# A change to a kernel

A Trainium2 kernel in raw Bass. Each change is traced through the code before it is run; then its result is given, and at the end why.

## The inputs

From the reference program:

~~~python
kernel_name = 'mk_hybrid_d1_jaxref_r8_c2da5f'
~~~

The reference program's inputs, by name, type and shape:

~~~text
L0_attn_a_x: float32 [16, 512, 128]
L0_attn_a_ln0_w: float32 [128]
L0_attn_a_ln0_b: float32 [128]
L0_attn_a_ln1_w: float32 [4, 128]
L0_attn_a_ln1_b: float32 [4, 128]
L0_attn_a_ln2_w: float32 [4, 128]
L0_attn_a_ln2_b: float32 [4, 128]
L0_attn_a_time_decay: float32 [4, 128]
L0_attn_a_time_first: float32 [4, 128]
L0_attn_a_tmk: float32 [4, 128]
L0_attn_a_tmv: float32 [4, 128]
L0_attn_a_tmr: float32 [4, 128]
L0_attn_a_Wk: float32 [4, 128, 128]
L0_attn_a_Wv: float32 [4, 128, 128]
L0_attn_a_Wr: float32 [4, 128, 128]
L0_attn_a_Wo: float32 [4, 128, 128]
L0_attn_a_cmk: float32 [4, 128]
L0_attn_a_cmr: float32 [4, 128]
L0_attn_a_Wck: float32 [4, 512, 128]
L0_attn_a_Wcv: float32 [4, 128, 512]
L0_attn_a_Wcr: float32 [4, 128, 128]
L0_attn_b_w_qkv: float32 [192, 128]
L0_attn_b_w_out: float32 [128, 64]
L0_attn_b_b_out: float32 [128]
L0_ffn_w_gate: float32 [352, 128]
L0_ffn_w_up: float32 [352, 128]
L0_ffn_w_down: float32 [128, 352]
~~~

## The kernel

This version passes the check below. Parts that the changes do not touch are left out, as marked.

~~~python
from contextlib import ExitStack
import concourse.bass as bass
from concourse import mybir
F32 = mybir.dt.float32
U32 = mybir.dt.uint32
I32 = mybir.dt.int32
ALU = mybir.AluOpType
ACT = mybir.ActivationFunctionType
AX = mybir.AxisListType.X
L, NB, T, C, F, I, D = 4, 16, 512, 128, 512, 352, 64
NT = T // 128
NR = L * NB
EPS = 1e-5
JUST_OVER_1 = 1.0 + 2.0 ** -22
SIXTH_UP, LEAST_UP = JUST_OVER_1 / 6.0, JUST_OVER_1 * 1e-12
MAGIC = 1.5 * 2.0 ** 22
STEP, FLOOR = 2.0 ** 22, 1.25 * 2.0 ** 22
LN2 = 0.6931471805599453
SEED = LN2 * 0.5 * (127.0 - 0.048852061236122075)
VERTEX, REST, LEAD = 1.4972871244454433, 0.7471212163971999, 1.0056154043227372
CAP, BIG = 30.0, 3.0e38
WK, WV, WR, WO, WCK, WCR, WCV, NW = 0, 1, 2, 3, 4, 8, 9, 13
# ... lines 23 to 29 stand in the diff
ATT_AT, FFN2_AT = FFN_AT + 16, FFN_AT + 25
TICKS = FFN2_AT + 35
class Waits:
    def __init__(self, engine):
        self.engine, self.seen = engine, {}
    def wait_ge(self, semaphore, value):
        if value > self.seen.get(semaphore, 0):
            self.seen[semaphore] = value
            self.engine.wait_ge(semaphore, value)
class Steps:
    def __init__(self, semaphore):
        self.semaphore, self.n = semaphore, 0
    def next(self):
        self.n += 1
        return self.semaphore, 1
    def so_far(self):
        return self.semaphore, self.n
class Bank:
    def __init__(self, ap):
        self.ap, self.until = ap, (None, 0)
    def hand_over(self, semaphore, value):
        before, self.until = self.until, (semaphore, value)
        return before
def hybrid_program(nc, x_in, weights, vecs, rows, fp4w, qkv, wout, mask, ident, out):
    ctx = ExitStack()
    with ctx:
# ... lines 56 to 73 left out
        W = sb("W", [128, L, NW * 128])
        vec = sb("vec", [128, NV, L])
        ew = sb("ew", [128, L])
        wneg = sb("wneg", [128, L])
        cw, cp, cz = [sb(k, [128, 2, L]) for k in ("cw", "cp", "cz")]
        capt, now = sb("capt", [128, L]), sb("now", [128, L])
        omt = sb("omt", [128, 3, L])
        row = sb("row", [128, 3, 128])
        WG = sb("WG", [128, I])
        WU = sb("WU", [128, I])
        WD = sb("WD", [128, 3, 128])
        wqkv = sb("wqkv", [64, 3, 128])
        AW = sb("AW", [128, 2, 128])
        wo_s = sb("wo_s", [64, 128])
        msk = sb("msk", [128, 128])
        idn = sb("idn", [128, 128])
        mhalf = sb("mhalf", [128, 2 * NT])
        ps = ctx.enter_context(nc.psum_tensor("ps", [128, 8, 512], F32))
        bank = [Bank(ps[:, k, :]) for k in range(8)]
        bT, bK, bV, bO, bF0, bF1, bR, bKV = bank
        pT, pK, pV, pO, pF0, pF1, pR, pKV = [k.ap for k in bank]
        bT2, pT2 = bT, pT
        z1, z2 = ring("z1", 2, [128, T]), ring("z2", 2, [128, T])
        h1 = ring("h1", 2, [128, T + 1])
        sr, p = ring("sr", 3, [128, T]), ring("p", 2, [128, T])
        xv = ring("xv", 2, [128, T])
        pp, aa, bb = [ring(k, 2, [128, T + 1]) for k in ("pp", "aa", "bb")]
        dd, ed, er = ring("d", 2, [128, T]), ring("ed", 2, [128, 2, T]), ring("er", 2, [128, T])
        s1, rv, rc, ag = [ring(k, 2, [128, T]) for k in ("s1", "rv", "rc", "ag")]
        dh1, past = ring("dh1", 2, [128, T]), ring("past", 2, [128, 2, T])
        xt, xk, xc, cr = [ring(k, 2, [128, T]) for k in ("xt", "xk", "xc", "cr")]
        kf = ring("kf", 3, [128, 4, T])
# ... lines 106 to 112 stand in the diff
        pM = ps[:, 6:8, 0:I]
        lent_T, lent_O, lent_V, lent_X, lent_Y, lent_M = {}, {}, {}, {}, {}, {}
        az, ax, av = z2, xc, sr
        WE = big[:, 0:2, :].rearrange("p a (k c) -> p (a k) c", k=4)
        P, PT = [kf[1], big], [kf[2], kf[0]]
        bS, pS, bY, pY = [bF0, bF1, bR, bF0], [pF0, pF1, pR, pF0], [bT, bO, bT, bO], [pT, pO, pT, pO]
        xi = ring("xi", 2, [128, T])
        iz = xi
        xsc = ring("xsc", 2, [128, 2, 32])
        hsc, ham = ring("hsc", 2, [128, 2, 88]), ring("ham", 2, [128, 11, 9])
        wsc = sb("wsc", [128, 2, 70])
        sm = ring("sm", 2, [128, 3, NT])
        n_in, n_1 = Norm("in", 2), Norm("ln1", 3)
        n_2 = Norm("ln2", 3, LN2_LAG, n_1)
        n_f, n_a = Norm("ff", 2), Norm("at", 2)
        x_here = [sem(f"x_here{b}") for b in range(4)] + [sem(f"x_here{4 * b}_on") for b in range(1, 4)]
        w_here = [sem(f"w_here{l}") for l in range(L)]
        small_here, att_here, fp4_here, stored = sem("small_here"), sem("att_here"), sem("fp4_here"), sem("stored")
# ... lines 131 to 146 left out
        cr_mm, cr_done, kv_mm, gate_done, x_done = [sem(k) for k in ("cr_mm", "cr", "kv_mm", "gate", "x")]
        q_steps, q_y, q_xq, q_turned, wg_done, wu_done, wd_done = [sem(k) for k in (
            "q_steps", "q_y", "q_xq", "q_turned", "wg", "wu", "wd")]
        aw_mm, aw_done = sem("aw_mm"), sem("aw")
# ... lines 151 to 159 left out
        sim_mm, msk_done, amax_done, ap_done, ari_done, p_turned, pt_done, pv_mm, a_x = [sem(k) for k in (
            "sim_mm", "msk", "amax", "ap", "ari", "p_turned", "pt", "pv_mm", "a_x")]
# ... lines 162 to 166 left out
        w_of = lambda r, k: W[:, r // NB, k * 128:(k + 1) * 128]
        v_of = lambda r, k: vec[:, k, r // NB:r // NB + 1]
        col = lambda a, r: a[:, r // NB:r // NB + 1]
        halves = lambda a, k: a[:, k * 2 * I:(k + 1) * 2 * I]
# ... lines 171 to 178 left out
        def vector():
            e = nc.vector
            w = Waits(e)
            def stats(g, n, src):
                w.wait_ge(g.nr, n + g.lag - g.size + 1)
                for k in range(NT // 2):
                    last = e.bn_stats(g.of(g.st, n)[:, 2 * k:2 * k + 2, :].rearrange("p a s -> p (a s)"),
                                      src[:, k * 256:(k + 1) * 256].rearrange("p (a c) -> p c a", a=2))
                last.then_inc(g.stats, 1)
            def prepare_vectors():
                w.wait_ge(small_here, 48)
                e.tensor_scalar(omt[:, :, :], vec[:, TMK:TMR + 1, :], -1.0, 1.0, ALU.mult, ALU.add).then_inc(vecs_done, 1)
                e.tensor_scalar(capt[:, :], vec[:, TF, :], -1.0, CAP, ALU.mult, ALU.add).then_inc(capt_done, 1)
                e.tensor_tensor(cw[:, :, :], vec[:, CMK:CMR + 1, :], vec[:, LN2W:LN2W + 1, :].to_broadcast([128, 2, L]), ALU.mult).then_inc(vecs_done, 1)
                e.tensor_tensor(cp[:, :, :], vec[:, CMK:CMR + 1, :], vec[:, LN2B:LN2B + 1, :].to_broadcast([128, 2, L]), ALU.mult).then_inc(vecs_done, 1)
                w.wait_ge(vecs_done, 3)
                e.tensor_tensor(cz[:, :, :], vec[:, LN2W:LN2W + 1, :].to_broadcast([128, 2, L]), cw[:, :, :], ALU.subtract).then_inc(vecs_done, 1)
                w.wait_ge(ew_done, 1)
                e.tensor_scalar(wneg[:, :], ew[:, :], -1.0, None, ALU.mult).then_inc(vecs_done, 1)
                w.wait_ge(capt_done, 1)
# ... lines 199 to 206 stand in the diff
                e.tensor_scalar(wk(WO), wk(WO), 0.5 * LEAD, None, ALU.mult).then_inc(w_mixed, 1)
                e.tensor_scalar(wk(WCV, 4), wk(WCV, 4), 0.5, None, ALU.mult).then_inc(w_mixed, 1)
                if l == 0:
                    w.wait_ge(vecs_done, 1)
                    for k, (matrix, mix) in enumerate(((WK, TMK), (WV, TMV), (WR, TMR))):
                        e.tensor_scalar(WE[:, 2 * k, :], wk(matrix), vec[:, mix, 0:1], None, ALU.mult)
                        e.tensor_scalar(WE[:, 2 * k + 1, :], wk(matrix), omt[:, mix - TMK, 0:1], None, ALU.mult).then_inc(we_done, 1)
            def block_max(am, values):
                return e.tensor_reduce(am, values, AX, ALU.max, apply_absolute_value=True)
            def block_scale(s, am):
                return e.tensor_scalar(s, am, SIXTH_UP, LEAST_UP, ALU.mult, ALU.max)
            def weights_scales(u):
                if u == 0:
                    w.wait_ge(fp4_here, 16)
                    am, s = [wsc[:, k, :] for k in range(2)]
                    block_max(am, blocks(qw)).then_inc(q_steps, 1)
                    w.wait_ge(q_steps, 1)
                    block_scale(s, am).then_inc(q_steps, 1)
                    w.wait_ge(q_steps, 2)
                    e.reciprocal(am, s).then_inc(q_steps, 1)
# ... lines 227 to 234 stand in the diff
                    w.wait_ge(q_steps, 5)
                    e.tensor_tensor(qt, qw, qm, ALU.add).then_inc(q_steps, 1)
                    w.wait_ge(q_steps, 6)
                    e.tensor_tensor(qt, qt, qm, ALU.subtract).then_inc(q_steps, 1)
            def init_stats(b):
                if 0 <= b < NB:
                    w.wait_ge(x_here[b if b < 4 else 3 + b // 4], 16 if b < 4 else 64)
                    stats(n_in, b, X[b])
            def init_affine(b):
                if 0 <= b < NB:
                    w.wait_ge(small_here, 48)
                    w.wait_ge(n_in.z, b + 1)
                    e.tensor_tensor(by_tok(iz[b % 2]), by_tok(iz[b % 2]), to_toks(0), ALU.mult).then_inc(in_x, 1)
                    w.wait_ge(in_x, 2 * b + 1)
                    e.tensor_tensor(by_tok(X[b]), by_tok(iz[b % 2]), to_toks(1), ALU.add).then_inc(in_x, 1)
# ... lines 250 to 310 left out
            def scan_bb(r):
                if 0 <= r < NR:
# ... lines 313 to 315 left out
                    e.tensor_tensor_scan(bb[r % 2][:, 1:T + 1], pT[:, :], ed[r % 2][:, 1, :], 0.0,
                                         ALU.mult, ALU.add).then_inc(bb_done, 1)
            def scan_aa(r):
                if 0 <= r < NR:
# ... lines 320 to 322 left out
                    e.tensor_tensor_scan(aa[r % 2][:, 1:T + 1], pT[:, :], s1[r % 2][:, :], 0.0,
# ... lines 324 to 352 left out
            def mix_r(r):
                if 0 <= r < NR:
                    w.wait_ge(cr_mm, r - 1)
# ... lines 356 to 359 left out
            def gate(r):
                if 0 <= r < NR:
                    w.wait_ge(cr_done, r + 1)
                    w.wait_ge(kv_mm, r + 1)
# ... lines 364 to 378 left out
                    block_scale(xsc[n % 2][:, 1, :], xsc[n % 2][:, 0, :]).then_inc(fx_s, 1)
            def fx_inverse(n):
                if n in range(2 * NB):
                    w.wait_ge(fx_s, n + 1)
                    e.reciprocal(xsc[n % 2][:, 0, :], xsc[n % 2][:, 1, :]).then_inc(fx_ri, 1)
            def fx_add(n):
                if n in range(2 * NB):
                    w.wait_ge(fx_m, n + 1)
                    e.scalar_tensor_tensor(out=fz[n % 3][:, 0:T], in0=pX[:, :], scalar=FLOOR, in1=fz[n % 3][:, 0:T],
                                           op0=ALU.max, op1=ALU.subtract).then_inc(fx_t, 1)
            def fx_sub(n):
                if n in range(2 * NB):
                    w.wait_ge(fx_t, n + 1)
                    e.scalar_tensor_tensor(out=fz[n % 3][:, 0:T], in0=pX[:, :], scalar=FLOOR, in1=fz[n % 3][:, 0:T],
                                           op0=ALU.max, op1=ALU.subtract).then_inc(fx_q, 1)
# ... lines 394 to 400 stand in the diff
                    e.tensor_tensor(hh[n % 3][:, j * I:(j + 1) * I], th[i % 2][:, 0:I], pU[j % 2][:, 0:I],
                                    ALU.mult).then_inc(hu_done, 1)
            def fh_max(n):
                if n in range(2 * NB):
                    w.wait_ge(hu_done, NT * n + NT)
                    w.wait_ge(fh_s, n - 1)
                    block_max(ham[n % 2][:, :, 0:8], hh[n % 3].rearrange("p (a k b) -> p a k b", a=11, b=16)).then_inc(fh_am, 1)
            def fh_scale(n):
                if n in range(2 * NB):
                    w.wait_ge(fh_xq[1], n - 1)
                    w.wait_ge(fh_am, n + 1)
                    block_scale(hsc[n % 2][:, 1, :].rearrange("p (a k) -> p a k", a=11), ham[n % 2][:, :, 0:8]).then_inc(fh_s, 1)
            def fh_inverse(n):
                if n in range(2 * NB):
                    w.wait_ge(fh_y[1], n - 1)
# ... lines 416 to 431 left out
            def a_mask(n, i):
                if n in range(NB):
                    last = chunk(pS[i], i)
                    w.wait_ge(att_here, 48)
                    w.wait_ge(sim_mm, NT * n + i + 1)
                    e.tensor_tensor(last, last, msk[:, :], ALU.add).then_inc(msk_done, 1)
# ... lines 438 to 447 left out
            def a_add(n):
                if n in range(NB):
# ... lines 450 to 452 left out
                    for j in range(NT):
                        last = e.scalar_tensor_tensor(
                            out=chunk(X[n], j), in0=chunk(pKV, j), scalar=sm[n % 2][:, 0, j:j + 1], in1=chunk(X[n], j),
                            op0=ALU.mult, op1=ALU.add)
                    last.then_inc(a_x, 1)
            prepare_vectors()
            for t in range(TICKS):
# ... lines 460 to 477 left out
                sub_d(t - 5)
                bn2(t - 8)
                rwkv(t - 7)
                fx_max(ffn_job(t - 2))
                a_bn(att_job(t - 2))
                init_stats(t)
                a_add(att_job(t - 7))
                fx_add(ffn_job(t - 3))
                mul_up(ffn_job(t - 5), 1)
                fx_sub(ffn_job(t - 3))
                variances(t - 2)
                mix_t(t - 4)
                fh_add(ffn_job(t - 6), 0)
                init_affine(t - 1)
                mul_up(ffn_job(t - 5), 2)
# ... lines 493 to 506 stand in the diff
                mul_rv(t - 5)
                mul_s1(t - 5)
                fh_inverse(ffn_job(t - 5))
                a_mask(att_job(t - 5), 0)
        def gpsimd():
            e = nc.gpsimd
            w, own = Waits(e), Steps(sem("gpsimd_steps"))
            def constants():
                e.memset(mhalf[:, :], -0.5).then_inc(consts, 1)
                for bufs, value in ((h1, 0.0), (pp, -1e38), (aa, 0.0), (bb, 0.0)):
                    for k in bufs:
                        e.memset(k[:, 0:1], value).then_inc(consts, 1)
            def roots(rs, st, done, scale=1.0, eps=EPS):
                k = st.shape[1]
                w.wait_ge(consts, PADS)
                e.tensor_scalar(rs[:, 2, :], st[:, :, 2], scale / 128.0, eps, ALU.mult, ALU.add).then_inc(*own.next())
# ... lines 523 to 526 left out
                e.tensor_tensor(rs[:, 1, :], rs[:, 1, :], rs[:, 0, :], ALU.mult).then_inc(done, 1)
            def rsqrt(g, n, scale=1.0, eps=EPS):
                w.wait_ge(g.z, n - g.size + 1)
                w.wait_ge(g.stats, n + 1)
                roots(g.of(g.rs, n), g.of(g.st, n), g.nr, scale, eps)
# ... lines 532 to 534 left out
            def weights_divided(u):
                if u == 0:
                    w.wait_ge(q_steps, 3)
                    e.tensor_tensor(blocks(qw), blocks(qw), spread(wsc[:, 0, :], NQ // 16), ALU.mult).then_inc(q_y, 1)
            def weights_scaled(u):
                if u == 0:
                    w.wait_ge(q_steps, 7)
                    e.tensor_tensor(blocks(qw), blocks(qt), spread(wsc[:, 1, :], NQ // 16), ALU.mult).then_inc(q_xq, 1)
# ... lines 543 to 551 left out
            def normalise(g, n, src, dst, parts, done):
                rs = g.of(g.rs, n)
                w.wait_ge(g.nr, n + g.lag + 1)
                for j in range(parts, NT):
                    last = e.tensor_scalar(chunk(dst, j), chunk(src, j), rs[:, 0, j:j + 1], rs[:, 1, j:j + 1], ALU.mult, ALU.add)
                last.then_inc(done, 1)
# ... lines 558 to 628 left out
                    e.tensor_tensor(h, h, spread(hsc[n % 2][:, 0, k * 44:(k + 1) * 44], 44), ALU.mult).then_inc(fh_y[k], 1)
            def fh_scaled(n, k):
                if n in range(2 * NB):
                    w.wait_ge(fh_q[k], n + 1)
                    h = blocks(halves(hh[n % 3], k))
                    e.tensor_tensor(h, h, spread(hsc[n % 2][:, 1, k * 44:(k + 1) * 44], 44), ALU.mult).then_inc(fh_xq[k], 1)
            def a_rsqrt(n):
                if n in range(NB):
                    rsqrt(n_a, n)
            def add_bias(n):
                if n in range(NB):
                    w.wait_ge(n_a.z, n + 1)
                    e.tensor_tensor(by_tok(X[n]), by_tok(X[n]), to_toks(2), ALU.add).then_inc(a_bias, 1)
            constants()
            for t in range(TICKS):
# ... lines 644 to 650 stand in the diff
                add_bias(att_job(t - 8))
                add_num(t - 8)
                fx_scaled(ffn_job(t - 6))
                fx_divided(ffn_job(t - 5))
                fh_divided(ffn_job(t - 8), 0)
                fh_scaled(ffn_job(t - 9), 1)
                add_den(t - 8)
                add_xb(t - 14)
                first_past(t - 11)
                arg_r(t - 7)
                rsqrts(t - 4)
                norm1_rest(t - 4)
                norm2_rest(t - 10)
# ... lines 664 to 670 stand in the diff
            def normalise(g, n, src, dst, parts=NT):
                rs = g.of(g.rs, n)
                w.wait_ge(g.nr, n + g.lag + 1)
                for j in range(parts):
                    last = e.activation(chunk(dst, j), chunk(src, j), ACT.Identity, bias=rs[:, 1, j:j + 1],
                                        scale=rs[:, 0, j:j + 1])
                last.then_inc(g.z, 1)
# ... lines 678 to 702 stand in the diff
                    normalise(n_1, r, X[r % NB], z1[r % 2], 2)
            def keep_h1(r):
                if 0 <= r < NR:
                    w.wait_ge(consts, PADS)
                    for early_use in (k_done, v_mm, r_mm):
                        w.wait_ge(early_use, min(r - 1, EARLY))
                    w.wait_ge(dh1_done, r - 1 - EARLY)
                    w.wait_ge(xt_done, r - 1 - EARLY)
                    w.wait_ge(xr_done, r - 1 - EARLY)
                    w.wait_ge(xv_done, r - 1 - EARLY)
                    w.wait_ge(turned1, r + 1)
                    e.activation(h1[r % 2][:, 1:T + 1], pT[:, :], ACT.Identity, bias=v_of(r, LN1B),
                                 scale=v_of(r, LN1W)).then_inc(h1_done, 1)
            def tanh_r(r):
                if 0 <= r < NR:
                    w.wait_ge(*lent_V[r])
                    w.wait_ge(r_mm, r + 1)
                    e.activation(pV[:, :], pR[:, :], ACT.Tanh, scale=0.5).then_inc(sr_done, 1)
            def args(r):
                if 0 <= r < NR:
# ... lines 723 to 727 left out
                    e.activation(ed[r % 2][:, 1, :], dd[r % 2][:, :], ACT.Relu, scale=-1.0).then_inc(args_done, 1)
            def exp_d(r):
                if 0 <= r < NR:
                    w.wait_ge(*lent_T[r])
                    w.wait_ge(args_done, r + 1)
                    e.activation(pT[:, :], ed[r % 2][:, 0, :], ACT.Exp, scale=-1.0).then_inc(ed_done, 1)
            def exp_k(r):
                if 0 <= r < NR:
                    w.wait_ge(args_done, r + 1)
                    e.activation(ed[r % 2][:, 1, :], ed[r % 2][:, 1, :], ACT.Exp, scale=-1.0).then_inc(ek_done, 1)
# ... lines 738 to 742 left out
            def seeds(r):
                if 0 <= r < NR:
# ... lines 745 to 748 left out
                    e.activation(rc[r % 2][:, :], rc[r % 2][:, :].bitcast(I32), ACT.Exp, bias=SEED,
                                 scale=-LN2 / 2.0 ** 24).then_inc(seed_done, 1)
# ... lines 751 to 759 left out
            def keep_past(r):
                if 0 <= r < NR:
# ... lines 762 to 764 left out
                    for k in range(2):
                        last = e.activation(past[r % 2][:, k, 1:T], pT2[:, 0:T - 1], ACT.Identity, bias=v_of(r, LN2B),
                                            scale=cz[:, k, r // NB:r // NB + 1])
                    last.then_inc(past_done, 1)
            def relu(r, f):
                if 0 <= r < NR:
                    w.wait_ge(kv_mm, r - 2)
# ... lines 772 to 779 left out
            def tanh_c(r):
                if 0 <= r < NR:
                    w.wait_ge(x_done, r - 1)
                    w.wait_ge(cr_mm, r + 1)
                    e.activation(cr[r % 2][:, :], pR[:, :], ACT.Tanh, scale=0.5).then_inc(cr_done, 1)
# ... lines 785 to 793 left out
            def keep_fx(n):
                if n in range(2 * NB):
# ... lines 796 to 799 left out
                    e.activation(fx[n % 2][:, :], pT[:, :], ACT.Copy).then_inc(fx_done, 1)
            def silu(n, j):
                if n in range(2 * NB):
# ... lines 803 to 806 left out
                    e.activation(th[i % 2][:, 0:I], pG[j % 2][:, 0:I], ACT.Silu).then_inc(silu_done, 1)
            def fx_magic(n):
                if n in range(2 * NB):
                    w.wait_ge(*lent_X[n])
                    w.wait_ge(fx_y, n + 1)
                    e.activation(pX[:, :], fz[n % 3][:, 0:T], ACT.Abs, scale=STEP).then_inc(fx_m, 1)
            def fh_magic(n, k):
                if n in range(2 * NB):
# ... lines 815 to 817 left out
                    e.activation(pM, by_two(halves(hh[n % 3], k)), ACT.Abs, scale=STEP).then_inc(fh_m[k], 1)
            def keep_hq(n, i):
                if n in range(2 * NB):
                    o, k = KC[i]
                    w.wait_ge(kv_mm, NR)
# ... lines 823 to 826 left out
                    e.activation(hq[n % 2][i][0:k, :], (pT, pO, pV)[i][0:k, :], ACT.Copy).then_inc(hq_done[i], 1)
            def put_x(n):
                if n in range(2 * NB):
                    w.wait_ge(*lent_Y[n])
                    w.wait_ge(a_x if n >= NB else f_res, n % NB + 1)
                    e.activation(pX[:, :], X[n % NB][:, :], ACT.Copy).then_inc(fx_x, 1)
            def keep_x(n):
                if n in range(2 * NB):
                    w.wait_ge(down_mm, n + 1)
                    e.activation(X[n % NB][:, :], pX[:, :], ACT.Copy).then_inc(f_x, 1)
# ... lines 837 to 841 left out
            def keep_ax(n):
                if n in range(NB):
                    w.wait_ge(cr_mm, NR)
# ... lines 845 to 847 left out
                    e.activation(ax[n % 2][:, :], pT[:, :], ACT.Copy).then_inc(ax_done, 1)
            def keep_ag(n):
                if n in range(NB):
                    w.wait_ge(sim_mm, NT * n - NT)
                    w.wait_ge(ag_mm, n + 1)
                    e.activation(ag[n % 2][:, :], pK[:, :], ACT.Copy, scale=0.125).then_inc(ag_done, 1)
            def keep_av(n):
                if n in range(NB):
# ... lines 856 to 858 left out
                    e.activation(av[n % 3][:, :], pV[:, :], ACT.Copy).then_inc(av_done, 1)
            def a_exp(n, i):
                if n in range(NB):
                    size, s = (i + 1) * 128, sm[n % 2]
                    w.wait_ge(kv_mm, NR)
# ... lines 864 to 867 left out
            def keep_pt(n, j):
                if n in range(NB):
                    w.wait_ge(pv_mm, n - 1)
                    w.wait_ge(p_turned, NT * n + j + 1)
                    e.activation(PT[n % 2][:, j, j * 128:T], pY[j][:, j * 128:T], ACT.Copy).then_inc(pt_done, 1)
            prepare_vectors()
            for t in range(TICKS):
                square(t - 12, 1)
                args(t - 6)
                tanh_c(t - 11)
                silu(ffn_job(t - 5), 0)
                fh_magic(ffn_job(t - 7), 1)
                seeds(t - 7)
                keep_hq(ffn_job(t - 8), 1)
                f_z(ffn_job(t - 2))
                keep_h1(t - 4)
                exp_r(t - 6)
                exp_k(t - 6)
                exp_d(t - 6)
                relu(t - 11, 2)
                keep_x(ffn_job(t - 9))
                relu(t - 11, 3)
                keep_pt(att_job(t - 7), 0)
# ... lines 891 to 897 stand in the diff
                keep_pt(att_job(t - 7), 3)
                keep_ag(att_job(t - 5))
                a_exp(att_job(t - 6), 1)
                tanh_r(t - 6)
                a_exp(att_job(t - 6), 2)
                keep_ax(att_job(t - 4))
                keep_hq(ffn_job(t - 8), 2)
                a_exp(att_job(t - 6), 3)
                fx_magic(ffn_job(t - 3))
                norm1(t - 3)
                silu(ffn_job(t - 5), 1)
                fh_magic(ffn_job(t - 6), 0)
                silu(ffn_job(t - 5), 2)
                init_z(t - 1)
                keep_fx(ffn_job(t - 4))
                square_1(t - 7)
                put_x(ffn_job(t - 8))
                silu(ffn_job(t - 5), 3)
                relu(t - 10, 0)
                a_z(att_job(t - 3))
                keep_hq(ffn_job(t - 7), 0)
                keep_past(t - 9)
                relu(t - 10, 1)
        def tensor():
            e = nc.tensor
            w = Waits(e)
            def turn(dst, src, done):
# ... lines 925 to 950 stand in the diff
                    w.wait_ge(*bT.hand_over(h1_done, r + 1))
                    w.wait_ge(n_1.z, r + 1)
                    w.wait_ge(z1_rest, r + 1)
                    turn(pT, z1[r % 2], turned1)
            def keys(r):
                if 0 <= r < NR:
                    w.wait_ge(*bK.hand_over(d_done, r + 1))
                    w.wait_ge(w_here[r // NB], 16)
                    if r < EARLY:
                        w.wait_ge(we_done, 1)
                        w.wait_ge(h1_done, r + 1)
                        e.matmul(pK[:, :], WE[:, 0, :], h1[r % 2][:, 1:T + 1], start=True, stop=False)
                        e.matmul(pK[:, :], WE[:, 1, :], h1[r % 2][:, 0:T], start=False, stop=True).then_inc(k_done, 1)
                    else:
                        w.wait_ge(xt_done, r + 1 - EARLY)
                        e.matmul(pK[:, :], w_of(r, WK), xt[r % 2][:, :], start=True, stop=True).then_inc(k_done, 1)
            def values(r):
                if 0 <= r < NR:
                    w.wait_ge(*bV.hand_over(s1_done, r + 1))
                    w.wait_ge(w_here[r // NB], 16)
# ... lines 971 to 978 left out
            def receptance(r):
                if 0 <= r < NR:
                    w.wait_ge(*bR.hand_over(sr_done, r + 1))
# ... lines 982 to 989 left out
            def lend_T(r):
                if 0 <= r < NR:
                    lent_T[r] = bT.hand_over(aa_done, r + 1)
            def lend_V(r):
                if 0 <= r < NR:
                    lent_V[r] = bV.hand_over(p_done, r + 1)
            def lend_O(r):
                if 0 <= r < NR:
                    lent_O[r] = bO.hand_over(rwkv_done, r + 1)
            def output(r):
                if 0 <= r < NR:
                    w.wait_ge(*bO.hand_over(xa_done, r + 1))
                    w.wait_ge(rwkv_done, r + 1)
                    w.wait_ge(w_mixed, W_OPS * (r // NB + 1))
                    for j in range(NT):
                        last = e.matmul(chunk(pO, j), chunk(rc[r % 2], j), w_of(r, WO), start=True, stop=True)
                    last.then_inc(wo_mm, 1)
            def turn2(r):
                if 0 <= r < NR:
                    w.wait_ge(*bT2.hand_over(xm_done, 2 * r + 2))
# ... lines 1010 to 1012 left out
            def ff_keys(r, f):
                if 0 <= r < NR:
                    w.wait_ge(xm_done, 2 * r + 1)
                    w.wait_ge(*(bF0, bF1)[f % 2].hand_over(relu_done[f], r + 1))
                    e.matmul((pF0, pF1)[f % 2][:, :], w_of(r, WCK + f), xk[r % 2][:, :], start=True, stop=True).then_inc(kf_mm[f], 1)
            def ff_gate(r):
                if 0 <= r < NR:
                    w.wait_ge(*bR.hand_over(cr_done, r + 1))
                    w.wait_ge(xm_done, 2 * r + 2)
                    for j in range(NT):
                        last = e.matmul(chunk(pR, j), chunk(xc[r % 2], j), w_of(r, WCR), start=True, stop=True)
                    last.then_inc(cr_mm, 1)
            def ff_values(r, half):
                if 0 <= r < NR:
                    if half == 0:
                        w.wait_ge(*bKV.hand_over(gate_done, r + 1))
                    w.wait_ge(sq_done[half], r + 1)
                    w.wait_ge(w_mixed, W_OPS * (r // NB + 1))
                    for f in (2 * half, 2 * half + 1):
                        for j in range(NT):
                            last = e.matmul(chunk(pKV, j), kf[r % 3][:, f, j * 128:(j + 1) * 128], w_of(r, WCV + f),
                                            start=f == 0 and j == 0, stop=f == 3, skip_group_check=True)
                    if half:
                        last.then_inc(kv_mm, 1)
            def f_turn(n):
                if n in range(2 * NB):
                    w.wait_ge(*bT.hand_over(fx_done, n + 1))
                    w.wait_ge(fx_xq, n + 1)
                    turn(pT, fz[n % 3], f_turned)
            def lend_X(n):
                if n in range(2 * NB):
                    lent_X[n] = bX.hand_over(fx_q, n + 1)
            def lend_Y(n):
                if n in range(2 * NB):
                    lent_Y[n] = bX.hand_over(f_x, n + 1)
            def lend_M(n, k):
                if n in range(2 * NB):
                    lent_M[n, k] = bR.hand_over(fh_q[k], n + 1), bKV.hand_over(fh_q[k], n + 1)
            def f_gate(n, j):
                if n in range(2 * NB):
                    w.wait_ge(wg_done, 1)
                    w.wait_ge(*bG[j % 2].hand_over(silu_done, NT * n + j + 1))
                    w.wait_ge(fx_done, n + 1)
                    e.matmul(pG[j % 2][:, 0:I], chunk(fx[n % 2], j), WG[:, :], start=True, stop=True).then_inc(g_mm, 1)
            def f_up(n, j):
                if n in range(2 * NB):
                    w.wait_ge(wu_done, 1)
                    w.wait_ge(*bU[j % 2].hand_over(hu_done, NT * n + j + 1))
                    w.wait_ge(fx_done, n + 1)
                    e.matmul(pU[j % 2][:, 0:I], chunk(fx[n % 2], j), WU[:, :], start=True, stop=True).then_inc(u_mm, 1)
            def h_turn(n, i):
                if n in range(2 * NB):
                    o, k = KC[i]
                    w.wait_ge(*(bT, bO, bV)[i].hand_over(hq_done[i], n + 1))
                    w.wait_ge(fh_xq[0], n + 1)
                    w.wait_ge(fh_xq[1], n + 1)
                    for j in range(NT):
                        last = e.transpose((pT, pO, pV)[i][0:k, j * 128:(j + 1) * 128],
                                           hh[n % 3][:, j * I + o:j * I + o + k], idn[:, :])
                    last.then_inc(h_turned[i], 1)
            def down(n):
                if n in range(2 * NB):
                    w.wait_ge(fx_x, n + 1)
                    w.wait_ge(wd_done, 1)
                    for i in range(3):
                        w.wait_ge(hq_done[i], n + 1)
                    for j in range(NT):
                        for i, (o, k) in enumerate(KC):
                            last = e.matmul(chunk(pX, j), hq[n % 2][i][0:k, j * 128:(j + 1) * 128], WD[0:k, i, :],
                                            start=False, stop=i == 2, skip_group_check=True)
                    last.then_inc(down_mm, 1)
            def a_turn(n):
                if n in range(NB):
                    w.wait_ge(*bT.hand_over(ax_done, n + 1))
                    w.wait_ge(n_a.z, n + 1)
                    turn(pT, az[n % 2], a_turned)
            def a_keys(n):
                if n in range(NB):
                    w.wait_ge(aw_done, 1)
                    w.wait_ge(*bK.hand_over(ag_done, n + 1))
                    w.wait_ge(ax_done, n + 1)
                    e.matmul(pK[:, :], AW[:, 0, :], ax[n % 2][:, :], start=True, stop=True).then_inc(ag_mm, 1)
            def a_values(n):
                if n in range(NB):
                    w.wait_ge(aw_done, 1)
                    w.wait_ge(*bV.hand_over(av_done, n + 1))
                    w.wait_ge(ax_done, n + 1)
                    for j in range(NT):
                        last = e.matmul(chunk(pV, j), chunk(ax[n % 2], j), AW[:, 1, :], start=True, stop=True)
                    last.then_inc(av_mm, 1)
            def similarity(n, i):
                if n in range(NB):
                    size = (i + 1) * 128
                    w.wait_ge(*bS[i].hand_over(ap_done, NT * n + i + 1))
# ... lines 1107 to 1109 left out
            def p_turn(n, j):
                if n in range(NB):
                    w.wait_ge(*bY[j].hand_over(pt_done, NT * n + j + 1))
                    w.wait_ge(ap_done, NT * n + NT)
                    for i in range(j, NT):
                        last = e.transpose(chunk(pY[j], i), P[n % 2][:, i, j * 128:(j + 1) * 128], idn[:, :])
                    last.then_inc(p_turned, 1)
            def p_values(n):
                if n in range(NB):
                    w.wait_ge(*bKV.hand_over(a_x, n + 1))
                    w.wait_ge(av_done, n + 1)
                    w.wait_ge(pt_done, NT * n + NT)
                    for i in range(NT):
                        for j in range(i + 1):
                            last = e.matmul(chunk(pKV, i), PT[n % 2][:, j, i * 128:(i + 1) * 128], chunk(av[n % 3], j),
                                            start=j == 0, stop=j == i)
                    last.then_inc(pv_mm, 1)
            for t in range(TICKS):
# ... lines 1128 to 1134 stand in the diff
                f_gate(ffn_job(t - 6), 2)
                ff_keys(t - 11, 1)
                lend_V(t - 7)
                f_turn(ffn_job(t - 5))
                f_gate(ffn_job(t - 6), 3)
                lend_M(ffn_job(t - 7), 0)
                lend_Y(ffn_job(t - 9))
                f_up(ffn_job(t - 6), 2)
                f_up(ffn_job(t - 6), 3)
                turn2(t - 10)
                ff_gate(t - 11)
                h_turn(ffn_job(t - 8), 0)
                f_gate(ffn_job(t - 5), 0)
                ff_values(t - 12, 0)
                h_turn(ffn_job(t - 8), 1)
# ... lines 1150 to 1163 left out
                ff_values(t - 12, 1)
                lend_M(ffn_job(t - 7), 1)
                similarity(att_job(t - 6), 2)
                p_turn(att_job(t - 7), 3)
                similarity(att_job(t - 6), 3)
                a_turn(att_job(t - 4))
                h_turn(ffn_job(t - 8), 2)
                f_up(ffn_job(t - 5), 0)
                p_values(att_job(t - 7))
                receptance(t - 6)
        def sync():
            e = nc.sync
            w = Waits(e)
            for b in range(NB):
                e.dma_start(by_tok(X[b]), x_in[b].rearrange("(j p) c -> p j c", p=128)).then_inc(x_here[b if b < 4 else 3 + b // 4], 16)
# ... lines 1179 to 1191 stand in the diff
                e.dma_start(by_tok(xi[n % 2]), x_in[n].rearrange("(j p) c -> p j c", p=128)).then_inc(xi_here[n % 2], 16)
            for n in range(NB):
                w.wait_ge(f_x, NB + n + 1)
                e.dma_start(out[n].rearrange("(j p) c -> p j c", p=128), by_tok(X[n])).then_inc(stored, 16)
            w.wait_ge(stored, 16 * NB)
        tensor()
        vector()
        gpsimd()
        scalar()
        sync()
def kernel(**inputs):
    import numpy as np
    import concourse.bacc as bacc
    from concourse.bass_utils import run_bass_kernel_spmd
    g = {k: np.asarray(v) for k, v in inputs.items()}
    a = lambda n: g["L0_attn_a_" + n]
    t = lambda n: np.swapaxes(a(n), 1, 2)
    wcv = t("Wcv").reshape(L, 4, 128, C).transpose(0, 2, 1, 3).reshape(L, 128, 4 * C)
    weights = np.concatenate([t("Wk"), t("Wv"), t("Wr"), t("Wo"), t("Wck"), t("Wcr"), wcv], axis=2).transpose(1, 0, 2)
# ... lines 1211 to 1213 left out
    def chunks(w):
        p = np.zeros((384, 128), w.dtype)
        p[:I] = w
        return p.reshape(3, 128, 128).transpose(1, 0, 2).reshape(128, 384)
    fp4w = np.concatenate([chunks(g["L0_ffn_w_gate"]), chunks(g["L0_ffn_w_up"]), g["L0_ffn_w_down"]], axis=1)
    mask = np.where(np.tril(np.ones((128, 128), bool)), np.float32(0), np.float32(-1e30)).astype(np.float32)
    arrays = {
        "x_in": g["L0_attn_a_x"], "weights": weights, "vecs": vecs, "rows": rows, "fp4w": fp4w,
        "qkv": g["L0_attn_b_w_qkv"].reshape(3, D, C).transpose(1, 0, 2), "wout": g["L0_attn_b_w_out"].T, "mask": mask,
# ... lines 1223 to 1231 left out
~~~

## The check

Each version is built for the chip and then run in the instruction-level simulator with its race detector on. The run must end, and the outputs must be finite and agree with the reference within bounds. A version can fail by a data race, a semaphore race, a deadlock, NaN or inf, wrong values, a read of memory that it has not written, or a refusal by the build. The simulator fills memory that was never written with NaN and refuses most reads of bytes that still belong to an earlier tile.

## Change 1, to the kernel above

~~~diff
--- before.py
+++ after.py
@@ -23,7 +23,7 @@
 LN1W, LN1B, LN2W, LN2B, TD, TF, TMK, TMV, TMR, CMK, CMR, NV = range(12)
 Q_G, Q_U, Q_D, NQ = 0, 384, 768, 1120
 KC = [(0, 128), (128, 128), (256, 96)]
-Q_AT = 58
+PREPARE_AT = (0, 12, 18, 26)
 FFN_AT = NR + 5
 LN2_LAG = 6
 EARLY = 10
@@ -106,7 +106,7 @@
         big = sb("big", [128, 4, T])
         Wl = [W[:, l, :] for l in range(L)]
         hh = [Wl[k][:, 0:NT * I] for k in range(3)]
-        qw, qm, qt = Wl[0][:, 0:NQ], Wl[1][:, 0:NQ], Wl[2][:, 0:NQ]
+        qw, qm, qt = Wl[1][:, 0:NQ], Wl[2][:, 0:NQ], Wl[3][:, 0:NQ]
         hq = [[Wl[3][:, k * T:(k + 1) * T] for k in range(3)], [ed[0][:, 0, :], ed[0][:, 1, :], ed[1][:, 0, :]]]
         fz, fx, th = z1 + [h1[0][:, 0:T]], dd, er
         bX, pX, bG, pG, bU, pU = bK, pK, [bV, bF0], [pV, pF0], [bO, bF1], [pO, pF1]
@@ -199,8 +199,8 @@
                 e.tensor_tensor(capt[:, :], capt[:, :], ew[:, :], ALU.add).then_inc(vecs_done, 1)
                 e.tensor_tensor(now[:, :], vec[:, TF, :], ew[:, :], ALU.subtract).then_inc(vecs_done, 1)
             def prepare(u):
-                if u in (0, 4, 8, 12):
-                    prepare_layer(u // 4)
+                if u in PREPARE_AT:
+                    prepare_layer(PREPARE_AT.index(u))
             def prepare_layer(l):
                 wk = lambda k, n=1: W[:, l, k * 128:(k + n) * 128]
                 w.wait_ge(w_here[l], 16)
@@ -227,8 +227,6 @@
             def weights_rounded(u):
                 if u == 0:
                     w.wait_ge(q_y, 1)
-                    w.wait_ge(kv_mm, 3 * NB)
-                    w.wait_ge(cr_mm, 3 * NB)
                     e.tensor_scalar(qm.bitcast(U32), qw.bitcast(U32), 0x7F800000, None, ALU.bitwise_and).then_inc(q_steps, 1)
                     w.wait_ge(q_steps, 4)
                     e.tensor_scalar(qm, qm, 1.0, MAGIC, ALU.max, ALU.mult).then_inc(q_steps, 1)
@@ -394,7 +392,6 @@
             def mul_up(n, j):
                 if n in range(2 * NB):
                     i = NT * n + j
-                    w.wait_ge(q_turned, 3)
                     w.wait_ge(h_turned[2], n - 2)
                     w.wait_ge(u_mm, i + 1)
                     w.wait_ge(silu_done, i + 1)
@@ -493,14 +490,14 @@
                 fx_scale(ffn_job(t - 2))
                 mul_up(ffn_job(t - 5), 3)
                 fh_sub(ffn_job(t - 6), 0)
-                weights_scales(t - Q_AT + 4)
+                weights_scales(t - 2)
                 fh_max(ffn_job(t - 5))
                 mix_k(t - 9)
                 mix_rt(t - 5)
                 mix_v(t - 5)
                 fx_inverse(ffn_job(t - 2))
                 prepare(t - 2)
-                weights_rounded(t - Q_AT - 3)
+                weights_rounded(t - 4)
                 fh_scale(ffn_job(t - 5))
                 mix_r(t - 9)
                 fh_add(ffn_job(t - 6), 1)
@@ -644,7 +641,7 @@
                 sub_dh1(t - 6)
                 add_res(ffn_job(t + 4))
                 mul_y(t - 9)
-                weights_divided(t - Q_AT - 2)
+                weights_divided(t - 5)
                 a_rsqrt(att_job(t - 5))
                 fh_scaled(ffn_job(t - 9), 0)
                 scaled_p(t - 9)
@@ -664,7 +661,7 @@
                 init_rsqrt(t - 2)
                 fh_divided(ffn_job(t - 8), 1)
                 f_rsqrt(ffn_job(t - 2))
-                weights_scaled(t - Q_AT - 5)
+                weights_scaled(t - 8)
         def scalar():
             e = nc.scalar
             w = Waits(e)
@@ -678,25 +675,23 @@
             def prepare_vectors():
                 w.wait_ge(small_here, 48)
                 e.activation(ew[:, :], vec[:, TD, :], ACT.Exp).then_inc(ew_done, 1)
-            def weights_kept():
-                for n, (dst, scale, done) in enumerate(((WG, 1.0, wg_done), (WU, 1.0, wu_done))):
+            def weights_kept(u, n):
+                if u == 0:
                     w.wait_ge(q_turned, n + 1)
-                    e.activation(dst[:, :], pT[:, 0:I], ACT.Copy, scale=scale).then_inc(done, 1)
-                w.wait_ge(q_turned, 3)
-                for n, (o, k) in enumerate(KC):
-                    last = e.activation(WD[0:k, n, :], pT[0:k, o:o + 128], ACT.Copy)
-                last.then_inc(wd_done, 1)
-            def folded_kept():
-                w.wait_ge(aw_mm, 1)
-                e.activation(AW[:, :, :], pT[:, 0:256].rearrange("p (a b) -> p a b", a=2), ACT.Copy).then_inc(aw_done, 1)
+                    if n < 2:
+                        e.activation((WG, WU)[n][:, :], pT[:, 0:I], ACT.Copy).then_inc((wg_done, wu_done)[n], 1)
+                    else:
+                        for m, (o, k) in enumerate(KC):
+                            last = e.activation(WD[0:k, m, :], pT[0:k, o:o + 128], ACT.Copy)
+                        last.then_inc(wd_done, 1)
+            def folded_kept(u):
+                if u == 0:
+                    w.wait_ge(aw_mm, 1)
+                    e.activation(AW[:, :, :], pT[:, 0:256].rearrange("p (a b) -> p a b", a=2), ACT.Copy).then_inc(aw_done, 1)
             def init_z(b):
                 if 0 <= b < NB:
                     w.wait_ge(in_x, 2 * b - 2)
                     normalise(n_in, b, X[b], iz[b % 2])
-            def weights_out(u):
-                if u == 0:
-                    weights_kept()
-                    folded_kept()
             def norm1(r):
                 if 0 <= r < NR:
                     w.wait_ge(turned1, r - 1)
@@ -891,7 +886,10 @@
                 keep_pt(att_job(t - 7), 1)
                 a_exp(att_job(t - 6), 0)
                 keep_av(att_job(t - 6))
-                weights_out(t - Q_AT - 15)
+                weights_kept(t - 9, 0)
+                weights_kept(t - 10, 1)
+                weights_kept(t - 11, 2)
+                folded_kept(t - 5)
                 norm2(t - 9)
                 square(t - 11, 0)
                 keep_pt(att_job(t - 7), 2)
@@ -925,26 +923,23 @@
                 for j in range(NT):
                     last = e.transpose(chunk(dst, j), chunk(src, j), idn[:, :])
                 last.then_inc(done, 1)
-            def weights_turned():
-                w.wait_ge(q_xq, 1)
-                for n, (off, done) in enumerate(((Q_G, wg_done), (Q_U, wu_done))):
-                    w.wait_ge(*bT.hand_over(done, 1))
+            def weights_turned(u, n):
+                if u == 0:
+                    w.wait_ge(q_xq, 1)
+                    w.wait_ge(*bT.hand_over((wg_done, wu_done, wd_done)[n], 1))
+                    off = (Q_G, Q_U, Q_D)[n]
                     for o, k in KC:
-                        last = e.transpose(pT[:, o:o + k], qw[0:k, off + o:off + o + 128], idn[0:k, 0:k])
+                        if n < 2:
+                            last = e.transpose(pT[:, o:o + k], qw[0:k, off + o:off + o + 128], idn[0:k, 0:k])
+                        else:
+                            last = e.transpose(pT[0:k, o:o + 128], qw[:, off + o:off + o + k], idn[:, :])
                     last.then_inc(q_turned, 1)
-                w.wait_ge(*bT.hand_over(wd_done, 1))
-                for o, k in KC:
-                    last = e.transpose(pT[0:k, o:o + 128], qw[:, Q_D + o:Q_D + o + k], idn[:, :])
-                last.then_inc(q_turned, 1)
-            def folded():
-                w.wait_ge(att_here, 48)
-                w.wait_ge(*bT.hand_over(aw_done, 1))
-                e.matmul(pT[:, 0:128], wqkv[:, 0, :], wqkv[:, 1, :], start=True, stop=True)
-                e.matmul(pT[:, 128:256], wqkv[:, 2, :], wo_s[:, :], start=True, stop=True).then_inc(aw_mm, 1)
-            def weights_in(u):
+            def folded(u):
                 if u == 0:
-                    weights_turned()
-                    folded()
+                    w.wait_ge(att_here, 48)
+                    w.wait_ge(*bT.hand_over(aw_done, 1))
+                    e.matmul(pT[:, 0:128], wqkv[:, 0, :], wqkv[:, 1, :], start=True, stop=True)
+                    e.matmul(pT[:, 128:256], wqkv[:, 2, :], wo_s[:, :], start=True, stop=True).then_inc(aw_mm, 1)
             def turn1(r):
                 if 0 <= r < NR:
                     w.wait_ge(small_here, 48)
@@ -1128,7 +1123,10 @@
                 lend_T(t - 7)
                 f_gate(ffn_job(t - 6), 1)
                 keys(t - 6)
-                weights_in(t - Q_AT - 16)
+                weights_turned(t - 9, 0)
+                weights_turned(t - 10, 1)
+                weights_turned(t - 11, 2)
+                folded(t - 5)
                 ff_keys(t - 11, 0)
                 f_up(ffn_job(t - 6), 1)
                 lend_X(ffn_job(t - 4))
@@ -1179,13 +1177,16 @@
                 if b == 0:
                     for d, s in ((vec[:, :, :], vecs), (row[:, :, :], rows), (idn[:, :], ident)):
                         e.dma_start(d, s).then_inc(small_here, 16)
-                if b % 4 == 1:
-                    e.dma_start(W[:, b // 4, :], weights[:, b // 4, :]).then_inc(w_here[b // 4], 16)
-            for d, s in ((wqkv[:, :, :], qkv), (wo_s[:, :], wout), (msk[:, :], mask)):
-                e.dma_start(d, s).then_inc(att_here, 16)
-            w.wait_ge(kv_mm, NB)
-            w.wait_ge(cr_mm, NB)
-            e.dma_start(qw, fp4w).then_inc(fp4_here, 16)
+                if b == 1:
+                    e.dma_start(W[:, 0, :], weights[:, 0, :]).then_inc(w_here[0], 16)
+                if b == 2:
+                    for d, s in ((wqkv[:, :, :], qkv), (wo_s[:, :], wout), (msk[:, :], mask)):
+                        e.dma_start(d, s).then_inc(att_here, 16)
+                if b == 3:
+                    e.dma_start(qw, fp4w).then_inc(fp4_here, 16)
+            w.wait_ge(q_turned, 3)
+            for l in range(1, L):
+                e.dma_start(W[:, l, :], weights[:, l, :]).then_inc(w_here[l], 16)
             for n in range(NB):
                 w.wait_ge(in_x, 2 * NB)
                 w.wait_ge(f_res, n - 1)
~~~

### Trace

1. Hunks in order.
 - `Q_AT` is replaced by `PREPARE_AT = (0, 12, 18, 26)`.
 - `qw, qm, qt` move from `Wl[0..2]` to `Wl[1..3]`, columns 0:1120.
 - `prepare` runs layers 1 to 3 at vector ticks 14, 20 and 28 (it was 6, 10, 14).
 - `weights_rounded` loses its waits on `kv_mm` and `cr_mm` at `3 * NB`; `mul_up` loses `q_turned, 3`.
 - Vector calls: `weights_scales(t - 2)`, `weights_rounded(t - 4)`. Gpsimd: `weights_divided(t - 5)`, `weights_scaled(t - 8)`.
 - Scalar: `weights_kept` is split over ticks 9, 10, 11; `folded_kept` runs at tick 5. These read bank `pT`.
 - Tensor: `weights_turned` is split over ticks 9, 10, 11; `folded` runs at tick 5. These hand over `bT`.
 - Sync: W layer 0 loads at b=1, the attention arrays at b=2, `fp4w` at b=3; layers 1 to 3 load after `q_turned >= 3`.

2. Does a late weight load overwrite staging data in use? `qw` gets `fp4w` (384+384+352 = 1120 columns). `weights_divided` and `weights_scaled` rewrite it, and the last readers are the transposes that count `q_turned` to 3. `qm` and `qt` are finished before `q_steps` 7 and `q_xq` 1, on which those transposes wait. Sync's `w.wait_ge(q_turned, 3)` therefore orders all three layer loads behind every staging access.

3. Are the removed `kv_mm` and `cr_mm` waits still needed in `weights_rounded`? They protected `Wl[1]` and `Wl[2]` as live weights of earlier layers. Staging now precedes those loads, so there is no earlier reader.

4. Does `mul_up` still have order against layers 0 to 2, whose bytes become `hh`? With `FFN_AT = NR + 5 = 69` the FFN jobs come after most of the RWKV rows. On the same vector queue, `gate(r)` waits `kv_mm, r + 1` and `cr_done, r + 1`, and `cr_done` follows `cr_mm`. The job mapping and the `gate` call are left out, so the exact row reached is not printed. Nothing shown points to a fault here.

5. Can vector and gpsimd block each other in the quantisation? Vector tick 2 raises `q_steps` to 3. Vector tick 4 `weights_rounded` waits `q_y`, from gpsimd tick 5. Earlier in vector tick 4, `init_affine(3)` already needs gpsimd's `init_rsqrt(3)`, at the end of gpsimd tick 5 and after `weights_divided`. So `q_y` is issued by then. The steps then go 4, 5, 6, 7, and `weights_scaled` at tick 8 can run.

6. New order on bank `bT`: can `folded` and `folded_kept`, both at tick 5, meet? `folded(t - 5)` takes the bank with `bT.hand_over(aw_done, 1)`. Whoever takes `bT` next waits for `aw_done >= 1`. That increment is made by scalar's `folded_kept(t - 5)`, in scalar tick 5.

7. Who takes `bT` next? `turn1` does: `w.wait_ge(*bT.hand_over(h1_done, r + 1))`. Its call line is left out, but its place can be bounded. Lines 1128 to 1149 and 1164 onward are printed and do not contain it, so it stands in 1150 to 1163: after `folded` and before `receptance(t - 6)` in the tick. Let its offset be s, as `turn1(t - s)`.

8. Could s be 3 or less? Take s = 3. On PE tick 6, `turn1(3)` would wait `n_1.z >= 4` from `norm1(3)`, in scalar tick 6. In scalar tick 6 `tanh_r(0)` stands before `norm1(t - 3)` and waits `r_mm >= 1`. That comes from `receptance(0)`, which ends PE tick 6, after `turn1(3)`. The version before the change would then hang, and it passes. A smaller s waits for a still later scalar tick. Hence s is at least 4.

9. Run s = 4.
 - PE tick 4: `turn1(0)` runs; the holder of `bT` becomes (`h1_done`, 1).
 - Scalar tick 4: `keep_h1(0)` raises `h1_done` to 1.
 - PE tick 5: `folded` waits `att_here` 48 and `h1_done` 1, both reachable, writes `pT`, and leaves the holder (`aw_done`, 1). `lend_T(t - 7)` and `turn2(t - 10)` are out of range, and FFN and attention jobs are far off. `turn1(1)` waits `aw_done >= 1`.
 - Scalar tick 5: `keep_h1(t - 4)`, r = 1, comes first and waits `w.wait_ge(turned1, r + 1)`, that is 2. That is the increment of `turn1(1)`. `folded_kept` stands later in the same scalar tick, after `keep_av` and `weights_kept`.
 So PE waits for `aw_done` in front of the transposes of `turn1(1)`, and scalar waits for `turned1` 2 in front of `folded_kept`. The cycle is closed.

10. Does an s above 4 escape? Then `turn1(0)` is issued on PE tick 5 or later, after `folded`, while scalar tick 4 holds `keep_h1(0)` waiting `turned1 >= 1`. Scalar cannot reach tick 5, so `aw_done` is never raised and PE stays on the bank. The cycle stands for each allowed s.

11. Can the engines reorder out of it? The Trainium skill says ScalarE is strict FIFO and that TensorE only pulls weight loads ahead while its matmuls keep program order. So `folded_kept` cannot pass `keep_h1(1)`, and no matmul of `turn1(1)` passes its wait.

12. Do the `Waits` filters drop a deciding wait? On scalar, `turned1` was last waited at 1 or below (`norm1` asks `r - 1`). On PE, `aw_done` has not been waited before. Both waits are emitted.

13. The same pattern stands at tick 9. `weights_turned(t - 9, 0)` leaves (`wg_done`, 1), the following `turn1(5)` at s = 4 needs it, and scalar tick 9 has `keep_h1(5)` before `weights_kept(t - 9, 0)`. In the old code `weights_out` ran at scalar tick `Q_AT + 15` = 73 and `weights_in` at PE tick 74, when all 64 rows had been turned. The same-tick placement is new.

14. Remaining places. The layer 1 load waits on `q_turned` 3, which is never reached, so vector tick 14 would stall too, as a consequence. Operands of the split transposes and copies are the old ones: PSUM read by scalar, written by PE, within bank 0. No illegal operand appears.

15. Ranking: the staging data is ordered, and no earlier race or unwritten read was found. The tick-5 cycle between `turn1` on PE and `keep_h1` before `folded_kept` on scalar is certain on every schedule. The forecast is a hang very early in the kernel.

Verdict before the run: it deadlocks (chance of passing: 4 in 100).

### Result

The version deadlocked.

~~~text
DeadlockException: Deadlock detected!
simulate(): machine quiescent with 16 timeline(s) still parked — deadlock:
  Core 0: PE waits for ACT, ACT waits for PE.
  Core 0: PE is stuck at I-62 (EventSemaphore, just before kernel.py:924): s_aw (Sem
~~~

## Trying a fix

Step 9 found this: PE, at I-62 before line 924 (`turn`'s transpose), waits on `s_aw` for `turn1(1)`; the message is cut there. Moving all four scalar copies one tick earlier also cures step 13's repetitions, restoring the old offset between `weights_out` and `weights_in`.

~~~diff
--- before.py
+++ after.py
@@ -887,8 +887,8 @@
                 a_exp(att_job(t - 6), 0)
                 keep_av(att_job(t - 6))
-                weights_kept(t - 9, 0)
-                weights_kept(t - 10, 1)
-                weights_kept(t - 11, 2)
-                folded_kept(t - 5)
+                weights_kept(t - 8, 0)
+                weights_kept(t - 9, 1)
+                weights_kept(t - 10, 2)
+                folded_kept(t - 4)
                 norm2(t - 9)
                 square(t - 11, 0)
~~~

Scalar tick 4 now copies the fold after `keep_h1(0)` and before `keep_h1(1)`, so `turn1(1)` gets `aw_done`. Ticks 8 to 10 do the same for the three weights, before `keep_past` needs `turn2`. `exp_d` precedes each copy, so the `aa_done` that `weights_turned` awaits should be reachable. The new risk is a left-out vector call before `scan_aa` that needs a later scalar call of that tick, or a race hidden by the early hang. Passing is likely. Chance of passing: 84 in 100.

The patched version passed the check.

The pass confirms that the copies, issued one scalar tick earlier, free the bank before `keep_h1` needs the next `turn1`; the patched version was not run on a chip. The patch cures the cycle at its cause and keeps the early staging and all waits. It gives up only the same-tick placement of the four copies. No run tested the shift of `folded_kept` apart from that of `weights_kept`, so neither is proven alone.

## Why change 1 failed

The rule comes from the code: each engine meets its waits in issue order, so whoever frees a lent bank must be issued before any wait there that depends on the bank's next user. Before the change, `weights_out` ran at scalar tick 73 and `weights_in` at PE tick 74, after all 64 `turn1` calls. Every `keep_h1` stood in front of the copies, but none of them waited for a `turn1` issued after `weights_in`.

A chip would hang too (not run): these are real semaphore waits, ScalarE is strict FIFO, and TensorE keeps matmuls in program order.

The trace in hindsight. Step 9 decided it, and the run bears it out. Steps 7 to 10 rested on the left-out `turn1` call. Step 8's lower bound of 4 recounts correctly, and the patched version excludes 5 or more: there `turn1(0)` would follow `folded` on PE tick 5 while scalar tick 4 holds `keep_h1(0)` ahead of `folded_kept`. So the offset is 4. Step 13's second cycle is real in the code, was not reached in the failing run, and is absent from the patched version. That version also settles steps 2 to 5, as far as the simulator goes: its staging in `Wl[1]` to `Wl[3]` and the dropped waits are unchanged.

To carry over. When a one-off use of a shared PSUM bank is moved into a running pipeline, check on the evacuating engine that its release is issued before any instruction there that needs the bank's next user, not merely in the same tick.
